# A change to a kernel

A Trainium2 kernel in Tile for eight cores. Each change is traced through the code before it is run; then its result is given, and at the end why.

## The inputs

From the reference program:

~~~python
kernel_name = 'mk_hybrid_d1_jaxref_r8_eeeca3'
~~~

The reference program's inputs, by name, type and shape, before any split over the cores:

~~~text
L0_attn_a_x: bfloat16 [4, 1024, 128]
L0_attn_a_wq: bfloat16 [128, 128]
L0_attn_a_aq: bfloat16 [16, 128]
L0_attn_a_bq: bfloat16 [128, 16]
L0_attn_a_wk: bfloat16 [128, 128]
L0_attn_a_ak: bfloat16 [16, 128]
L0_attn_a_bk: bfloat16 [128, 16]
L0_attn_a_wv: bfloat16 [128, 128]
L0_attn_a_av: bfloat16 [16, 128]
L0_attn_a_bv: bfloat16 [128, 16]
L0_attn_a_wo: bfloat16 [128, 128]
L0_attn_a_ao: bfloat16 [16, 128]
L0_attn_a_bo: bfloat16 [128, 16]
L0_attn_b_Wq: bfloat16 [128, 128]
L0_attn_b_bq: bfloat16 [128]
L0_attn_b_Wkd: bfloat16 [128, 64]
L0_attn_b_bkd: bfloat16 [64]
L0_attn_b_Wku: bfloat16 [32, 256]
L0_attn_b_bku: bfloat16 [256]
L0_attn_b_Wo: bfloat16 [128, 128]
L0_attn_b_bo: bfloat16 [128]
L0_ffn_router_w: bfloat16 [8, 128]
L0_ffn_w1: bfloat16 [8, 512, 128]
L0_ffn_w2: bfloat16 [8, 128, 512]
~~~

## The kernel

This version passes the check below.

~~~python
import math
import ml_dtypes
import numpy as np
import concourse.bass as bass
from concourse import mybir
BF = mybir.dt.bfloat16
F32 = mybir.dt.float32
U32 = mybir.dt.uint32
ACT = mybir.ActivationFunctionType
ALU = mybir.AluOpType
ET = mybir.EngineType
D = 128
H = 16
EPS = 1e-5
SCALE = 1.0 / math.sqrt(8.0)
KB = 1024
LOW, HIGH = 1e-20, 1e30
def input_shard_spec():
    return {"L0_attn_a_x": (("core_a", "core_b"), None, None)}
class Lane:
    def __init__(self):
        self.q = []
        self.due = 0.0
class Side:
    def __init__(self):
        self.lanes = [Lane(), Lane(), Lane()]
        self.now = 0.0
    def add(self, gen, lane=0):
        ln = self.lanes[lane]
        if not ln.q:
            ln.due = self.now
        ln.q.append(gen)
    def step(self, lane=0):
        ln = self.lanes[lane]
        while ln.q:
            try:
                ln.due = max(ln.due, self.now) + next(ln.q[0])
                return True
            except StopIteration:
                ln.q.pop(0)
        return False
    def advance(self, dt):
        self.now += dt
        for i, ln in enumerate(self.lanes):
            while ln.q and ln.due <= self.now:
                self.step(i)
    def ahead(self, dt):
        ln = self.lanes[0]
        while ln.q and ln.due <= self.now + dt:
            self.step(0)
    def until(self, cond):
        while not cond():
            if not self.step(1) and not self.step(0):
                assert self.step(2)
    def drain(self):
        while self.step(0) or self.step(1) or self.step(2):
            pass
def kernel(tc, ins, outs):
    nc = tc.nc
    out = outs[0]
    groups = [list(range(8))]
    bf = ml_dtypes.bfloat16
    eye = np.eye(128, dtype=bf)
    hm = np.zeros((128, 16), np.float32)
    for p in range(128):
        hm[p, p // 8] = 1.0
    kk = np.arange(128)[:, None]
    qq = np.arange(64)[None, :]
    dm = np.stack([(kk <= 2 * qq + p) for p in range(2)]).astype(bf)
    qp_np = np.stack([256.0 * np.arange(4)[None, :] + 2 * np.arange(128)[:, None] + a for a in range(2)])
    qp_d = nc.inline_tensor(qp_np.astype(np.float32), name="qp_c")
    ki_d = nc.inline_tensor(np.broadcast_to(np.arange(1024, dtype=np.float32), (128, 1024)).copy(), name="ki_c")
    eye_d = nc.inline_tensor(eye, name="eye_c")
    hm_d = nc.inline_tensor(hm, name="hm_c")
    dm_d = nc.inline_tensor(dm, name="dm_c")
    with (
        tc.sbuf_pool(name="cst", bufs=1) as cst,
        tc.sbuf_pool(name="wk", bufs=2) as wk,
        tc.sbuf_pool(name="pp", bufs=1) as pp,
        tc.psum_pool(name="ps", bufs=1) as ps,
    ):
        cnt = {"big": 0, "hp": 0, "y": 0}
        def big():
            i = cnt["big"] % 3
            cnt["big"] += 1
            return ps.tile([128, 1024], F32, name=f"big{i}", offset=i * 4 * KB)
        def hpt():
            i = cnt["hp"] % 2
            cnt["hp"] += 1
            return ps.tile([128, 1024], F32, name=f"hp{i}", offset=i * 4 * KB)
        def yt():
            i = cnt["y"] % 3
            cnt["y"] += 1
            return ps.tile([128, 2, 128], F32, name=f"y{i}", offset=(4 + i) * 2 * KB)
        def acct():
            return ps.tile([128, 2, H, 9], F32, name="acc", offset=12 * KB)
        def misc(shape, dt):
            return ps.tile(shape, dt, name="misc", offset=14 * KB)
        def pro(i, shape, dt):
            return ps.tile(shape, dt, name=f"pro{i}", offset=i * 2 * KB)
        SP, AC, PL = nc.sync, nc.scalar, nc.gpsimd
        xin = ins["L0_attn_a_x"]
        xk = cst.tile([128, 8, D], BF, name="xk")
        xv = xin[0].rearrange("(k p) d -> p k d", p=128)
        ident = cst.tile([128, 128], BF, name="ident")
        a4 = [cst.tile([64, 128], BF, name=f"a4_{i}") for i in range(2)]
        b4 = [cst.tile([128, 2, 32], BF, name=f"b4_{i}") for i in range(2)]
        w4 = cst.tile([128, 4, 128], BF, name="w4")
        hmt = cst.tile([128, 16], F32, name="hmt")
        dmt = cst.tile([128, 64], BF, name="dmt")
        xo = cst.tile([128, 4, D], BF, name="xo")
        warm = cst.tile([128, 512], BF, name="warm")
        names = ["q", "k", "v", "o"]
        for b in b4:
            nc.vector.memset(b[:], 0.0)
        nc.vector.memset(warm[:], 0.0)
        def ld(eng, dst, src):
            eng.dma_start(out=dst, in_=src)
        def ldw(eng, i):
            ld(eng, w4[:, i, :], ins[f"L0_attn_a_w{names[i]}"][:, :])
        def lda(eng, i):
            ld(eng, a4[i // 2][32 * (i % 2) : 32 * (i % 2) + 16, :], ins[f"L0_attn_a_a{names[i]}"][:, :])
        def ldb(eng, i):
            ld(eng, b4[i // 2][:, i % 2, 0:16], ins[f"L0_attn_a_b{names[i]}"][:, :])
        par_pe = nc.tensor.partition_id() % 2
        nc.scalar.preload_act_table_set("natural_log_exp_and_others")
        ld(SP, xk[:, 0:4, :], xv[:, 0:4, :])
        ld(AC, ident[:], eye_d[:, :])
        ldb(PL, 0)
        ldb(PL, 1)
        ld(SP, xk[:, 4:8, :], xv[:, 4:8, :])
        ldw(SP, 0)
        lda(AC, 0)
        ldw(SP, 1)
        lda(AC, 1)
        ld(SP, hmt[:], hm_d[:, :])
        ldb(PL, 2)
        ldb(PL, 3)
        ldw(SP, 2)
        lda(AC, 2)
        par = nc.sync.partition_id() % 2
        ld(SP, dmt[:], dm_d[bass.ds(par, 1), :, :].rearrange("a p f -> p (a f)"))
        ldw(SP, 3)
        lda(SP, 3)
        xov = xin[0].rearrange("(t p a) d -> a p t d", p=128, a=2)
        ld(SP, xo[:], xov[bass.ds(par, 1)].rearrange("a p t d -> (a p) t d"))
        qpos = cst.tile([128, 4], F32, name="qpos")
        ld(SP, qpos[:], qp_d[bass.ds(par, 1), :, :].rearrange("a p t -> p (a t)"))
        rw = cst.tile([8, 128], BF, name="rw")
        ld(SP, rw[:], ins["L0_ffn_router_w"][:, :])
        w1t = cst.tile([128, 1, 4096], BF, name="w1t")
        w2t = cst.tile([128, 4, 1024], BF, name="w2t")
        nc.sync.dma_start_transpose(out=w1t[:], in_=ins["L0_ffn_w1"][:, :, :].rearrange("e f d -> (e f) d"))
        nc.sync.dma_start_transpose(out=w2t[:], in_=ins["L0_ffn_w2"][:, :, :].rearrange("e d f -> (e d) f"))
        wqb = cst.tile([128, 128], BF, name="wqb")
        ld(SP, wqb[:], ins["L0_attn_b_Wq"][:, :])
        wkd = cst.tile([128, 64], BF, name="wkd")
        ld(SP, wkd[:], ins["L0_attn_b_Wkd"][:, :])
        wku = cst.tile([65, 256], BF, name="wku")
        ld(SP, wku[0:32, :], ins["L0_attn_b_Wku"][:, :])
        ld(SP, wku[32:64, :], ins["L0_attn_b_Wku"][:, :])
        ld(SP, wku[64:65, :], ins["L0_attn_b_bku"][None, :])
        wob = cst.tile([128, 128], BF, name="wob")
        ld(SP, wob[:], ins["L0_attn_b_Wo"][:, :])
        bqb = cst.tile([128, 1], BF, name="bqb")
        ld(SP, bqb[:], ins["L0_attn_b_bq"][:, None])
        bkb = cst.tile([128, 1], BF, name="bkb")
        ld(SP, bkb[:], ins["L0_attn_b_bku"][0:128][:, None])
        bkd = cst.tile([64, 1], BF, name="bkd")
        ld(SP, bkd[:], ins["L0_attn_b_bkd"][:, None])
        bob = cst.tile([1, 128], BF, name="bob")
        ld(SP, bob[:], ins["L0_attn_b_bo"][None, :])
        ones1 = cst.tile([1, 128], BF, name="ones1")
        mhalf = cst.tile([128, 8], F32, name="mhalf")
        econ = cst.tile([128, 2], F32, name="econ")
        iot = cst.tile([128, 8], F32, name="iot")
        bkdf = cst.tile([64, 1], F32, name="bkdf")
        ones128 = cst.tile([128, 128], BF, name="ones128")
        cxs = cst.tile([128, 4, H, 8], BF, name="cxs")
        okc = cst.tile([128, 4], BF, name="okc")
        oks = cst.tile([128, 8, 4], BF, name="oks")
        okn = cst.tile([1, 1], F32, name="okn")
        redo_u = cst.tile([1, 1], U32, name="redo_u")
        xTs = [cst.tile([128, 256], BF, name=f"xT{i}") for i in range(2)]
        combs = [cst.tile([128, 2, 8], F32, name=f"comb{i}") for i in range(2)]
        bkbf = cst.tile([128, 1], F32, name="bkbf")
        epst = cst.tile([128, 1], F32, name="epst")
        p0 = [pp.tile([128, 4, 256], BF, name=f"p0_{i}") for i in range(4)]
        p1 = [pp.tile([128, 4, 256], BF, name=f"p1_{i}") for i in range(3)]
        p2 = [pp.tile([128, 8, 128], BF, name=f"p2_{i}") for i in range(2)]
        p3 = [pp.tile([128, 16, 128], BF, name=f"p3_{i}") for i in range(1)]
        va = [cst.tile([128, 8, H, 9], BF, name=f"va{i}") for i in range(2)]
        qm = cst.tile([128, H, 512], BF, name="qm")
        kt = [cst.tile([128, 8, 128], BF, name=f"kt{i}") for i in range(2)]
        xr = [cst.tile([128, 2, D], F32, name=f"xr{i}") for i in range(2)]
        gla = [cst.tile([64, 8, 256], BF, name=f"gla{i}") for i in range(2)]
        gl = [cst.tile([65, 4, 64, 2], BF, name=f"gl{i}") for i in range(2)]
        x3 = [cst.tile([128, 2, D], F32, name=f"x3_{i}") for i in range(2)]
        bT = [cst.tile([64, 128], BF, name=f"bT{i}") for i in range(2)]
        weff = cst.tile([128, 4, 128], BF, name="weff")
        rT = cst.tile([128, 8], BF, name="rT")
        xnT = cst.tile([128, 1024], BF, name="xnT")
        qt = cst.tile([128, 512], BF, name="qt")
        sched = tc.manual_schedule(engines={ET.PE, ET.Activation, ET.DVE, ET.Pool})
        sched.__enter__()
        nc.vector.memset(epst[:], EPS)
        nc.gpsimd.memset(va[0][:, :, :, 8:9], 1.0)
        for t in p1:
            nc.gpsimd.memset(t[:, :, 0:64], 0.0)
        for t in p3:
            nc.gpsimd.memset(t[:, :, 0:64], 0.0)
        def init_late():
            nc.gpsimd.memset(mhalf[:], -0.5)
            nc.gpsimd.memset(econ[:], math.e)
            for e in range(8):
                nc.gpsimd.memset(iot[:, e : e + 1], float(e))
            nc.gpsimd.memset(va[1][:, :, :, 8:9], 1.0)
            for g in gl:
                nc.gpsimd.memset(g[64:65], 1.0)
            nc.gpsimd.memset(ones1[:], 1.0)
            nc.gpsimd.tensor_copy(bkdf[:], bkd[:])
            nc.gpsimd.tensor_copy(bkbf[:], bkb[:])
            nc.gpsimd.memset(ones128[:], 1.0)
        lnt = []
        for g in range(2):
            lnt.append((
                cst.tile([128, 4, 6], F32, name=f"sta{g}"), cst.tile([128, 4, 2], F32, name=f"mva{g}"),
                cst.tile([128, 4], F32, name=f"rsa{g}"), cst.tile([128, 4, D], BF, name=f"xna{g}"),
            ))
        def ln_stats(g):
            st, mv, rs, xn = lnt[g]
            for t in range(4):
                nc.vector.bn_stats(st[:, t, :], xk[:, 4 * g + t, :])
                if t:
                    nc.vector.bn_aggr(mv[:, t - 1, :], st[:, t - 1, :])
                yield
            nc.vector.bn_aggr(mv[:, 3, :], st[:, 3, :])
        def ln_rstd(g):
            st, mv, rs, xn = lnt[g]
            nc.scalar.activation(rs[:], mv[:, :, 1], ACT.Ln, bias=epst[:])
            nc.scalar.activation(rs[:], rs[:], ACT.Exp, scale=-0.5)
        def ln_norm(g, t):
            st, mv, rs, xn = lnt[g]
            nc.vector.tensor_scalar(
                xn[:, t, :], xk[:, 4 * g + t, :], mv[:, t, 0:1], rs[:, t : t + 1], op0=ALU.subtract, op1=ALU.mult
            )
        def weights_a(i, pt):
            k = 32 * (i % 2)
            nc.tensor.matmul(pt, lhsT=w4[:, i, :], rhs=ident[:], start=True, stop=False)
            nc.tensor.matmul(
                pt, lhsT=a4[i // 2][k : k + 16, :], rhs=bT[i // 2][k : k + 16, :], start=False, stop=True
            )
        def q_proj(g, pt):
            nc.tensor.matmul(
                pt, lhsT=weff[:, 0, :],
                rhs=xnT[:, 512 * g : 512 * g + 512].rearrange("p (j a) -> p a j", a=2)[
                    :, bass.ds(par_pe, 1), :
                ].rearrange("p a j -> p (a j)"),
                start=True, stop=True,
            )
        def mask_q(src, h0, h1, half):
            for h in range(h0, h1):
                nc.vector.tensor_scalar(
                    qm[:, h, 256 * half : 256 * half + 256], src, hmt[:, h : h + 1], None, op0=ALU.mult
                )
        def mask_pool(src, h0, h1, half):
            nc.gpsimd.tensor_tensor(
                qm[:, h0:h1, 256 * half : 256 * half + 256],
                src.unsqueeze(1).to_broadcast([128, h1 - h0, 256]),
                hmt[:, h0:h1].unsqueeze(2).to_broadcast([128, h1 - h0, 256]), op=ALU.mult,
            )
        def v_proj(g, pt):
            for k in range(4):
                nc.tensor.matmul(
                    pt[:, k, :], lhsT=xnT[:, 128 * (4 * g + k) : 128 * (4 * g + k) + 128], rhs=weff[:, 2, :],
                    start=True, stop=True,
                )
        def b_t(i, pt):
            nc.tensor.matmul(pt, lhsT=b4[i][:].rearrange("p a b -> p (a b)"), rhs=ident[:], start=True, stop=True)
        wm = pro(6, [128, 512], F32)
        def warmup(n):
            for i in range(n):
                nc.tensor.matmul(wm[:, 0:128], lhsT=warm[:, 0:128], rhs=warm[:, 0:128], start=True, stop=True)
        warmup(30)
        list(ln_stats(0))
        ln_rstd(0)
        ls1 = ln_stats(1)
        next(ls1)
        next(ls1)
        bps = pro(0, [64, 128], F32)
        b_t(0, bps[:])
        nc.scalar.mul(bT[0][:], bps[:], 1.0 / 16.0)
        wps = [pro(i, [128, 128], F32) for i in (1, 2, 3)]
        for i in range(2):
            weights_a(i, wps[i][:])
        warmup(4)
        nc.scalar.copy(weff[:, 0, :], wps[0][:])
        nc.scalar.copy(weff[:, 1, :], wps[1][:])
        tp = pro(4, [128, 4, 128], BF)
        for t in range(4):
            ln_norm(0, t)
            nc.tensor.transpose(tp[:, t, :], lnt[0][3][:, t, :], ident[:])
            warmup(1)
        list(ls1)
        nc.vector.tensor_copy(xnT[:, 0:512], tp[:].rearrange("p n f -> p (n f)"))
        bps = pro(0, [64, 128], F32)
        b_t(1, bps[:])
        nc.scalar.mul(bT[1][:], bps[:], 1.0 / 16.0)
        warmup(6)
        qp = pro(5, [128, 256], F32)
        q_proj(0, qp[:])
        kp = misc([128, 512], F32)
        nc.tensor.matmul(kp[:], lhsT=weff[:, 1, :], rhs=xnT[:, 0:512], start=True, stop=True)
        weights_a(2, wps[2][:])
        nc.vector.tensor_copy(qt[:, 0:256], qp[:])
        nc.scalar.copy(kt[0][:, 0:4, :].rearrange("p k s -> p (k s)"), kp[:])
        nc.scalar.copy(weff[:, 2, :], wps[2][:])
        ln_rstd(1)
        warmup(3)
        mask_pool(qt[:, 0:256], 12, 16, 0)
        done = set()
        vp = misc([128, 4, 128], F32)
        v_proj(0, vp)
        nc.scalar.copy(va[0][:, 0:4, :, 0:8], vp[:].rearrange("p k (h d) -> p k h d", h=H))
        def startup2():
            yield 0.4
            tp = misc([128, 4, 128], BF)
            for t in range(0, 4, 2):
                ln_norm(1, t)
                ln_norm(1, t + 1)
                yield 0.7
            for t in range(4):
                nc.tensor.transpose(tp[:, t, :], lnt[1][3][:, t, :], ident[:])
            yield 0.5
            nc.vector.tensor_copy(xnT[:, 512:1024], tp[:].rearrange("p n f -> p (n f)"))
            yield 0.7
            qp = misc([128, 256], F32)
            q_proj(1, qp[:])
            yield 0.4
            nc.vector.tensor_copy(qt[:, 256:512], qp[:])
            for h in range(8, 16, 4):
                mask_pool(qt[:, 256:512], h, h + 4, 1)
            yield 0.3
            kp = misc([128, 512], F32)
            nc.tensor.matmul(kp[:], lhsT=weff[:, 1, :], rhs=xnT[:, 512:1024], start=True, stop=True)
            yield 0.5
            nc.vector.tensor_copy(kt[0][:, 4:8, :].rearrange("p k s -> p (k s)"), kp[:])
            yield 0.5
            vp = misc([128, 4, 128], F32)
            v_proj(1, vp)
            for h in range(0, 4, 2):
                mask_q(qt[:, 256:512], h, h + 2, 1)
                state["qa"] += 2
                yield 0.3
            nc.vector.tensor_copy(va[0][:, 4:8, :, 0:8], vp[:].rearrange("p k (h d) -> p k h d", h=H))
            done.add("kv1")
            for h in range(4, 8, 2):
                yield 0.5
                mask_q(qt[:, 256:512], h, h + 2, 1)
                state["qa"] += 2
            init_late()
            yield 0.6
            wps = misc([128, 128], F32)
            weights_a(3, wps[:])
            yield 0.6
            nc.vector.tensor_copy(weff[:, 3, :], wps[:])
            yield 0.6
            rps = misc([128, 8], F32)
            nc.tensor.matmul(rps[:], lhsT=rw[:], rhs=ident[0:8, 0:8], start=True, stop=True)
            yield 0.6
            nc.vector.tensor_copy(rT[:], rps[:])
            yield 0.3
        pc = [0, 0, 0, 0]
        def diag_units(half):
            u = []
            for r in range(4):
                nh = (4, 4, 8, 16)[r]
                for g in range(16 // nh):
                    u.append((half, 4 * half + r, r, range(nh * g, nh * g + nh)))
            return u
        def full_units():
            return [(1, kb, None, range(4 * g, 4 * g + 4)) for g in range(4) for kb in range(4)]
        def exact(ktt, vat):
            kio = wk.tile([128, 1024], F32, name="kio", bufs=1)
            nc.sync.dma_start(out=kio[:], in_=ki_d[:, :])
            with tc.For_i(0, 4, 1) as t:
                with tc.For_i(0, 16, 1) as h:
                    sc = wk.tile([128, 1024], F32, name="xsc", bufs=1)
                    nc.vector.tensor_scalar(
                        sc[:], kio[:], qpos[:, bass.ds(t, 1)], -1e30, op0=ALU.is_gt, op1=ALU.mult
                    )
                    ql = qm[:, bass.ds(h, 1), bass.ds(t * 128, 128)].rearrange("p a n -> p (a n)")
                    for c in range(2):
                        sp = misc([128, 512], F32)
                        nc.tensor.matmul(
                            sp[:], lhsT=ql, rhs=ktt[:, 4 * c : 4 * c + 4, :].rearrange("p k s -> p (k s)"),
                            start=True, stop=True,
                        )
                        nc.vector.tensor_tensor(
                            sc[:, 512 * c : 512 * c + 512], sp[:], sc[:, 512 * c : 512 * c + 512], op=ALU.add
                        )
                    m = wk.tile([128, 2], F32, name="xm", bufs=1)
                    nc.vector.tensor_reduce(m[:, 0:1], sc[:], axis=mybir.AxisListType.X, op=ALU.max)
                    nc.vector.tensor_scalar(m[:, 0:1], m[:, 0:1], -SCALE, None, op0=ALU.mult)
                    pr = wk.tile([128, 1024], BF, name="xp", bufs=1)
                    nc.scalar.activation(
                        pr[:], sc[:], ACT.Exp, scale=SCALE, bias=m[:, 0:1], accum_out=m[:, 1:2]
                    )
                    tp = misc([128, 8, 128], BF)
                    for k in range(8):
                        nc.tensor.transpose(tp[:, k, :], pr[:, 128 * k : 128 * k + 128], ident[:])
                    prT = wk.tile([128, 8, 128], BF, name="xpT", bufs=1)
                    nc.vector.tensor_copy(prT[:], tp[:])
                    op = misc([128, 8], F32)
                    for k in range(8):
                        nc.tensor.matmul(
                            op[:], lhsT=prT[:, k, :],
                            rhs=vat[:, k, bass.ds(h, 1), 0:8].rearrange("p a d -> p (a d)"),
                            start=(k == 0), stop=(k == 7),
                        )
                    nc.vector.reciprocal(m[:, 1:2], m[:, 1:2])
                    nc.vector.tensor_scalar(
                        cxs[:, bass.ds(t, 1), bass.ds(h, 1), :].rearrange("p a b d -> p (a b d)"), op[:],
                        m[:, 1:2], None, op0=ALU.mult,
                    )
        def fill(pt, n):
            for i in range(n):
                nc.tensor.matmul(pt[:, 0:128], lhsT=warm[:, 0:128], rhs=warm[:, 0:128], start=True, stop=True)
        def attention(ktt, vat, side, after, before, before_av=lambda unit: None):
            units = diag_units(0) + full_units() + diag_units(1)
            n_u = len(units)
            sps, pts, accs = {}, {}, {}
            def views(u, sp):
                half, kb, r, heads = u
                nh = len(heads)
                if r == 1:
                    v = sp[:].rearrange("p (b f) -> p b f", b=2)[:, :, 0:384].rearrange("p b (j n) -> p b j n", j=2)
                    return v, (lambda j: v[:, j // 2, j % 2, :])
                v = sp[:].rearrange("p (j n) -> p j n", j=nh)
                return v, (lambda j: v[:, j, :])
            def scores(i):
                half, kb, r, heads = units[i]
                n = 256 if r is None else 256 - 64 * r
                before(i, units[i])
                sp = sps[i] = big()
                _, sv = views(units[i], sp)
                hi = 256 * half + 256
                if i == 0 and state["n"]:
                    fill(sp, 14)
                for j, h in enumerate(heads):
                    nc.tensor.matmul(sv(j), lhsT=ktt[:, kb, :], rhs=qm[:, h, hi - n : hi], start=True, stop=True)
            def softexp(i):
                half, kb, r, heads = units[i]
                nh = len(heads)
                sp = sps.pop(i)
                v, _ = views(units[i], sp)
                ty = r or 0
                pool = (p0, p1, p2, p3)[ty]
                pt = pts[i] = pool[pc[ty] % len(pool)]
                pc[ty] += 1
                if ty == 1:
                    o = pt[:, :, 64:256].rearrange("p (b j) n -> p b j n", b=2)
                    dg = pt[:, :, 64:128]
                elif ty == 3:
                    o = pt[:, :, 64:128]
                    dg = o
                else:
                    o = pt[:]
                    dg = pt[:, :, 0:64]
                nc.scalar.activation(o, v, ACT.Exp, scale=SCALE)
                if r is not None:
                    nc.vector.tensor_tensor(
                        dg, dg, dmt[:].unsqueeze(1).to_broadcast([128, nh, 64]), op=ALU.mult
                    )
            def av(i):
                half, kb, r, heads = units[i]
                pt = pts.pop(i)
                before_av(units[i])
                last = i + 1 == n_u or units[i + 1][0] != half
                first = half not in accs
                if first:
                    accs[half] = acct()
                acc = accs[half]
                for j, h in enumerate(heads):
                    if (r or 0) < 2:
                        blocks = [(0, pt[:, j, 0:128]), (1, pt[:, j, 128:256])]
                    else:
                        blocks = [(1, pt[:, j, :])]
                    for t, ap in blocks:
                        nc.tensor.matmul(
                            acc[:, t, h, :], lhsT=ap, rhs=vat[:, kb, h, :],
                            start=first, stop=last, skip_group_check=True,
                        )
                        first = False
                if last:
                    after(half, acc)
            cnt["big"] = 0
            scores(0)
            scores(1)
            for i in range(n_u):
                dt = 0.24 if units[i][2] == 1 else 0.3
                softexp(i)
                side.advance(dt)
                if i + 2 < n_u:
                    scores(i + 2)
                side.advance(dt)
                if i >= 1:
                    av(i - 1)
                if i == n_u - 4:
                    state["stop"] = True
                if i == n_u - 2:
                    fill(big(), 8)
                side.advance(dt)
            fill(big(), 14)
            av(n_u - 1)
        def post_attn(n, half, acc, wo_ap, res, bias):
            rc = wk.tile([128, 2, H, 1], F32, name="rc")
            nc.vector.reciprocal(rc[:], acc[:, :, :, 8:9])
            cx = wk.tile([128, 2, H, 8], BF, name="cx")
            nc.vector.tensor_tensor(
                cx[:], acc[:, :, :, 0:8], rc[:].to_broadcast([128, 2, H, 8]), op=ALU.mult
            )
            rcs[half] = rc
            return project(half, cx[:], wo_ap, res, bias)
        def range_check(n, half, rc):
            yield 2.5
            ok = wk.tile([128, 2, H, 1], F32, name="ok")
            nc.vector.tensor_scalar(ok[:], rc[:], 1.0 / LOW, None, op0=ALU.is_le)
            nc.vector.scalar_tensor_tensor(ok[:], rc[:], 1.0 / HIGH, ok[:], op0=ALU.is_ge, op1=ALU.mult)
            with nc.allow_low_precision("zeros and ones"):
                nc.vector.tensor_reduce(
                    okc[:, 2 * n + half : 2 * n + half + 1], ok[:].rearrange("p t h o -> p (t h o)"),
                    axis=mybir.AxisListType.X, op=ALU.min,
                )
            if n and half:
                done.add("checked")
            yield 0.1
        def project(half, cx, wo_ap, res, bias):
            yield 0.7
            tp = misc([128, 2, 128], BF)
            for t in range(2):
                nc.tensor.transpose(tp[:, t, :], cx[:, t].rearrange("p h d -> p (h d)"), ident[:])
            yield 0.33
            cT = wk.tile([128, 2, 128], BF, name="cT")
            nc.vector.tensor_copy(cT[:], tp[:])
            yield 0.33
            yp = misc([128, 2, 128], F32)
            for t in range(2):
                if bias is not None:
                    nc.tensor.matmul(yp[:, t, :], lhsT=ones1[:], rhs=bias, start=True, stop=False)
                nc.tensor.matmul(yp[:, t, :], lhsT=cT[:, t, :], rhs=wo_ap, start=bias is None, stop=True)
            yield 0.4
            nc.vector.tensor_tensor(xr[half][:], yp[:], res, op=ALU.add)
            yield 0.34
        def ln_T(xt, dst, tag):
            st = wk.tile([128, 2, 6], F32, name=f"st{tag}")
            mv = wk.tile([128, 2, 2], F32, name=f"mv{tag}")
            rs = wk.tile([128, 2], F32, name=f"rs{tag}")
            xn = wk.tile([128, 2, D], BF, name=f"xn{tag}")
            for t in range(2):
                nc.vector.bn_stats(st[:, t, :], xt[:, t, :])
            for t in range(2):
                nc.vector.bn_aggr(mv[:, t, :], st[:, t, :])
            nc.vector.tensor_scalar(rs[:], mv[:, :, 1], EPS, None, op0=ALU.add)
            nc.gpsimd.tensor_tensor(rs[:], rs[:], mhalf[:, 0:2], op=ALU.pow)
            yield 1.75
            for t in range(2):
                nc.vector.tensor_scalar(
                    xn[:, t, :], xt[:, t, :], mv[:, t, 0:1], rs[:, t : t + 1], op0=ALU.subtract, op1=ALU.mult
                )
            yield 0.68
            tp = misc([128, 2, 128], BF)
            for t in range(2):
                nc.tensor.transpose(tp[:, t, :], xn[:, t, :], ident[:])
            yield 0.35
            nc.vector.tensor_copy(dst, tp[:].rearrange("p n f -> p (n f)"))
            yield 0.35
        def pre_moe(half, box):
            xT, comb = xTs[half], combs[half]
            yield from ln_T(xr[half], xT[:], "m")
            box.append(xT)
            lp = misc([128, 2, 8], F32)
            for t in range(2):
                nc.tensor.matmul(lp[:, t, :], lhsT=xT[:, 128 * t : 128 * t + 128], rhs=rT[:], start=True, stop=True)
            yield 0.35
            mx = wk.tile([128, 2, 8], F32, name="mx")
            ix = wk.tile([128, 2, 8], U32, name="ix")
            dd = wk.tile([128, 2], F32, name="dd")
            ed = wk.tile([128, 2], F32, name="ed")
            for t in range(2):
                nc.vector.max(mx[:, t, :], lp[:, t, :])
            nc.vector.tensor_tensor(dd[:], mx[:, :, 1], mx[:, :, 0], op=ALU.subtract)
            nc.gpsimd.tensor_tensor(ed[:], econ[:], dd[:], op=ALU.pow)
            for t in range(2):
                nc.vector.max_index(ix[:, t, :], mx[:, t, :], lp[:, t, :])
            side.add(gates(mx, ix, ed, comb, box, 2.4 if half else 0.7), 1)
            if half in rcs:
                side.add(range_check(state["n"], half, rcs.pop(half)), 1)
            yield 0.1
        def gates(mx, ix, ed, comb, box, wait):
            yield wait
            ixf = wk.tile([128, 2, 8], F32, name="ixf")
            nc.vector.tensor_copy(ixf[:], ix[:])
            o1 = wk.tile([128, 2, 8], F32, name="o1")
            oh = wk.tile([128, 2, 8], F32, name="oh")
            ib = iot[:].unsqueeze(1).to_broadcast([128, 2, 8])
            nc.vector.tensor_tensor(o1[:], ib, ixf[:, :, 0:1].to_broadcast([128, 2, 8]), op=ALU.is_equal)
            nc.vector.tensor_tensor(oh[:], ib, ixf[:, :, 1:2].to_broadcast([128, 2, 8]), op=ALU.is_equal)
            yield 0.5
            g = wk.tile([128, 2, 2], F32, name="g")
            nc.vector.tensor_tensor(oh[:], oh[:], ed[:].unsqueeze(2).to_broadcast([128, 2, 8]), op=ALU.mult)
            nc.vector.tensor_scalar(g[:, :, 1], ed[:], 1.0, None, op0=ALU.add)
            nc.vector.tensor_tensor(o1[:], o1[:], oh[:], op=ALU.add)
            nc.vector.reciprocal(g[:, :, 0], g[:, :, 1])
            yield 0.4
            nc.vector.tensor_tensor(comb[:], o1[:], g[:, :, 0:1].to_broadcast([128, 2, 8]), op=ALU.mult)
            box.append(comb)
            yield 0.2
        def add_expert(y, half, e, last):
            for t in range(2):
                dst = xr[half][:, t, :]
                if e == 7:
                    dst = x3[half][:, t, :] if last is None else last[half][t][:]
                nc.vector.scalar_tensor_tensor(
                    dst, y[:, t, :], combs[half][:, t, e : e + 1], xr[half][:, t, :], op0=ALU.mult, op1=ALU.add
                )
        hpre = [cst.tile([128, 1024], F32, name=f"hpre{i}") for i in range(6)]
        def early(n, pre):
            for g in range(6):
                if state["stop"]:
                    return
                state["busy"] = True
                for c2 in range(2):
                    hp = misc([128, 512], F32)
                    for c in range(2):
                        f0 = 512 * g + 256 * c2 + 128 * c
                        nc.tensor.matmul(
                            hp[:, 256 * c : 256 * c + 256], lhsT=w1t[:, 0, f0 : f0 + 128], rhs=xTs[0][:],
                            start=True, stop=True,
                        )
                    yield 0.4
                    nc.vector.tensor_copy(hpre[g][:, 512 * c2 : 512 * c2 + 512], hp[:])
                    if c2:
                        pre[g] = hpre[g]
                        state["busy"] = False
                    yield 0.65
        def moe(pre, side, at_half, last=None):
            hps, hts, ys = dict(pre), {}, {}
            def mm1(g):
                half, e = g // 8, g % 8
                if g in hps:
                    return
                hps[g] = hpt()
                side.until(lambda: boxes[half])
                for c in range(4):
                    nc.tensor.matmul(
                        hps[g][:, 256 * c : 256 * c + 256],
                        lhsT=w1t[:, 0, 512 * e + 128 * c : 512 * e + 128 * c + 128],
                        rhs=xTs[half][:], start=True, stop=True,
                    )
            def mm2(g):
                half, e = g // 8, g % 8
                hT = hts.pop(g)
                y = ys[g] = yt()
                for t in range(2):
                    if t:
                        side.advance(0.2)
                    for c in range(4):
                        nc.tensor.matmul(
                            y[:, t, :], lhsT=hT[:, c, 128 * t : 128 * t + 128], rhs=w2t[:, c, 128 * e : 128 * e + 128],
                            start=(c == 0), stop=(c == 3),
                        )
            def combine(g):
                half, e = g // 8, g % 8
                y = ys.pop(g)
                side.until(lambda: len(boxes[half]) > 1)
                add_expert(y, half, e, last)
                if g == 7:
                    at_half()
            for g in range(16):
                hp = hps.pop(g)
                hT = hts[g] = wk.tile([128, 4, 256], BF, name="hT", bufs=3)
                nc.scalar.activation(hT[:], hp[:].rearrange("p (c n) -> p c n", c=4), ACT.Gelu)
                if g == 15 and last is None:
                    nc.scalar.preload_act_table_set("exp_and_others")
                side.advance(0.2)
                if 8 <= g < 14:
                    mm1(g + 2)
                side.advance(0.2)
                if g < 8:
                    side.ahead(0.7)
                mm2(g)
                if g in (1, 2):
                    mm1(len(pre) + g - 1)
                if len(pre) <= g < 8:
                    mm1(g + 2)
                side.advance(0.2)
                for k in range(g - 2, g if g > 3 else g - 1):
                    if k in ys:
                        combine(k)
                if g == 7:
                    combine(7)
                side.advance(0.2)
            combine(15)
        pair_v = nc.gpsimd.partition_id() // 2
        side = Side()
        state = {"masks": 0, "kv": 0, "qa": 0, "stop": False, "busy": False, "va": 0, "n": 0, "pool": 0}
        rcs = {}
        def latent(half):
            x3T = wk.tile([128, 256], BF, name="x3T")
            yield from ln_T(x3[half], x3T[:], "b")
            pr = misc([128, 512], F32)
            lp, qps = pr[0:64, 0:256], pr[:, 256:512]
            nc.tensor.matmul(lp, lhsT=wkd[:], rhs=x3T[:], start=True, stop=True)
            nc.tensor.matmul(qps, lhsT=wqb[:], rhs=x3T[:], start=True, stop=True)
            yield 0.35 if half else 2.0
            gm = wk.tile([64, 256], BF, name="gm")
            qtb = wk.tile([128, 256], BF, name="qtb")
            def exchange():
                nc.scalar.activation(gm[:], lp, ACT.Gelu, bias=bkdf[:])
                cm = tc.collective(replica_groups=groups, shared_outs=[gla[half][:]], sems=1)
                cc = cm.__enter__()
                (recv,) = cc.sems
                n = cc.remote_dma_broadcast_einops(gla[half][:], gm[:], remote_sem=recv, repeat="R p f -> S p R f")
                cc.wait_inc(recv, n, acquire=[gla[half][:]])
                cm.__exit__(None, None, None)
            def kv():
                nc.gpsimd.tensor_copy(
                    gl[half][0:64].rearrange("p k s a -> p a k s"),
                    gla[half][:].rearrange("p (c a) (k s) -> p c a k s", a=2, s=64)[
                        :, bass.ds(pair_v, 1)
                    ].rearrange("p c a k s -> p (c a) k s"),
                )
                mask_pool(qtb[:], 12, 16, half)
                state["pool"] += 1
                yield 0.6
                kps = misc([128, 512], F32)
                nc.tensor.matmul(
                    kps[:], lhsT=wku[0:64, 0:128], rhs=gl[half][0:64].rearrange("p k s a -> p (k s a)"),
                    start=True, stop=True,
                )
                yield 0.6 if half else 0.0
                dst = kt[1][:, 4 * half : 4 * half + 4, :].rearrange("p k s -> p (k s)")
                nc.vector.tensor_scalar(dst, kps[:], bkbf[:, 0:1], None, op0=ALU.add)
                state["kv"] += 1
                yield 3.0 if half else 1.6
                vps = misc([128, 4, 128], F32)
                for k in range(4):
                    nc.tensor.matmul(
                        vps[:, k, :], lhsT=gl[half][:, k].rearrange("p s a -> p (s a)"), rhs=wku[:, 128:256],
                        start=True, stop=True,
                    )
                yield 0.5
                nc.vector.tensor_copy(
                    va[1][:, 4 * half : 4 * half + 4, :, 0:8], vps[:].rearrange("p k (h d) -> p k h d", h=H)
                )
                state["va"] += 1
                yield 0.6
            def queries():
                nc.vector.tensor_scalar(qtb[:], qps, bqb[:, 0:1], None, op0=ALU.add)
                side.add(masks(half, qtb), 1)
                yield 0.1
            if half:
                yield from queries()
                exchange()
                fill(misc([128, 128], F32), 30)
                yield 2.0
            else:
                exchange()
                yield from queries()
                yield 1.5
            yield from kv()
        def masks(half, qtb):
            for h in range(0, 12, 2):
                yield 0.4
                while h > 2 and not state["kv"]:
                    yield 0.05
                mask_q(qtb[:], h, h + 2, half)
                state["masks"] += 2
        om = [[cst.tile([128, 128], BF, name=f"om{i}{t}") for t in range(2)] for i in range(2)]
        ob = [[cst.tile([128, 8, 128], BF, name=f"ob{i}{t}") for t in range(2)] for i in range(2)]
        ov = out.rearrange("c (t p a) d -> t p c (a d)", p=128, a=2)
        def output(half, flags=False):
            if flags:
                side.until(lambda: "checked" in done)
            outs_ = [ob[half][t][:] for t in range(2)] + ([oks[:]] if flags else [])
            cm = tc.collective(replica_groups=groups, shared_outs=outs_, sems=len(outs_))
            cc = cm.__enter__()
            if flags:
                n = cc.remote_dma_broadcast_einops(oks[:], okc[:], remote_sem=cc.sems[2], repeat="R p f -> S p R f")
                cc.wait_inc(cc.sems[2], n, acquire=[oks[:]])
            for t in range(2):
                n = cc.remote_dma_broadcast_einops(
                    ob[half][t][:], om[half][t][:], remote_sem=cc.sems[t], repeat="R p f -> S p R f"
                )
            for t in range(2):
                cc.wait_inc(cc.sems[t], n, acquire=[ob[half][t][:]])
            cm.__exit__(None, None, None)
            yield 0.5
            for t in range(2):
                eng = nc.scalar if half and t else nc.sync
                eng.dma_start(
                    out=ov[2 * half + t], in_=ob[half][t][:].rearrange("p (c a) d -> p c (a d)", a=2)
                )
            yield 0.5
        def redo():
            def experts(half, last):
                for e in range(8):
                    hT = wk.tile([128, 4, 256], BF, name="hT", bufs=3)
                    for c2 in range(2):
                        hp = misc([128, 512], F32)
                        for c in range(2):
                            f0 = 512 * e + 256 * c2 + 128 * c
                            nc.tensor.matmul(
                                hp[:, 256 * c : 256 * c + 256], lhsT=w1t[:, 0, f0 : f0 + 128], rhs=xTs[half][:],
                                start=True, stop=True,
                            )
                        nc.scalar.activation(
                            hT[:, 2 * c2 : 2 * c2 + 2, :], hp[:].rearrange("p (c n) -> p c n", c=2), ACT.Gelu
                        )
                    y = yt()
                    for t in range(2):
                        for c in range(4):
                            nc.tensor.matmul(
                                y[:, t, :], lhsT=hT[:, c, 128 * t : 128 * t + 128],
                                rhs=w2t[:, c, 128 * e : 128 * e + 128], start=(c == 0), stop=(c == 3),
                            )
                    add_expert(y, half, e, last)
            for half in range(2):
                mask_pool(qt[:, 256 * half : 256 * half + 256], 0, 16, half)
            for n in range(2):
                exact(kt[n], va[n])
                for half in range(2):
                    cx = cxs[:, 2 * half : 2 * half + 2]
                    if n:
                        side.add(project(half, cx, wob[:], x3[half][:], bob[:]))
                    else:
                        side.add(project(half, cx, weff[:, 3, :], xo[:, 2 * half : 2 * half + 2, :], None))
                    side.add(pre_moe(half, []))
                    side.drain()
                    experts(half, om if n else None)
                if n == 0:
                    for half in range(2):
                        side.add(latent(half))
                        side.drain()
            for half in range(2):
                side.add(output(half))
                side.drain()
        side.add(startup2())
        boxes, pre = [[], []], {}
        def after_a(half, acc):
            side.add(post_attn(0, half, acc, weff[:, 3, :], xo[:, 2 * half : 2 * half + 2, :], None))
            side.add(pre_moe(half, boxes[half]))
            if half == 0:
                side.add(early(0, pre))
        def before_a(i, unit):
            half, kb, r, heads = unit
            if i < 2:
                mask_q(qt[:, 0:256], 4 * i, 8 * i + 4, 0)
            if half == 1:
                side.until(lambda: state["qa"] >= min(heads[-1] + 1, 8) and (r is None or "kv1" in done))
        attention(kt[0], va[0], side, after_a, before_a)
        side.until(lambda: not state["busy"])
        moe(pre, side, lambda: side.add(latent(0)))
        side.until(lambda: state["masks"] >= 4)
        side.add(latent(1))
        boxes, pre = [[], []], {}
        state["stop"] = False
        state["n"] = 1
        def after_b(half, acc):
            side.add(post_attn(1, half, acc, wob[:], x3[half][:], bob[:]))
            side.add(pre_moe(half, boxes[half]))
            if half == 0:
                side.add(early(1, pre))
        def before_b(i, unit):
            half, kb, r, heads = unit
            side.until(lambda: state["masks"] >= 12 * half + min(heads[-1] + 1, 12))
            side.until(lambda: heads[-1] < 12 or state["pool"] > half)
            side.until(lambda: state["kv"] >= (1 if r is None else half + 1))
        def before_av(unit):
            half, kb, r, heads = unit
            side.until(lambda: state["va"] >= (1 if r is None else half + 1))
        attention(kt[1], va[1], side, after_b, before_b, before_av)
        side.until(lambda: not state["busy"])
        moe(pre, side, lambda: side.add(output(0, True)), om)
        side.drain()
        side.add(output(1))
        side.drain()
        fp = yt()
        nc.tensor.matmul(
            fp[:, 0, 0:32], lhsT=ones128[:], rhs=oks[:].rearrange("p r n -> p (r n)"), start=True, stop=True
        )
        nc.vector.tensor_reduce(okn[:], fp[0:1, 0, 0:32], axis=mybir.AxisListType.X, op=ALU.min)
        nc.vector.tensor_scalar(redo_u[:], okn[:], 127.5, None, op0=ALU.is_lt)
        flag = nc.values_load(redo_u[0:1, 0:1], min_val=0, max_val=1)
        with tc.If(flag != 0):
            redo()
        sched.__exit__(None, None, None)
~~~

## The check

Each version is built for the chip and then run in the instruction-level simulator with its race detector on. The run must end, and the outputs must be finite and agree with the reference within bounds. A version can fail by a data race, a semaphore race, a deadlock, NaN or inf, wrong values, a read of memory that it has not written, or a refusal by the build. The simulator fills memory that was never written with NaN and refuses most reads of bytes that still belong to an earlier tile. Tile gives a tile its slot at its first write; tiles of one tag take their slots in the order in which the code first writes them, while other ready work may be reordered; a deadlock over slots is found when the kernel is built. The race detector takes semaphore waits and drains, with what follows from them, as order. Queue order serves between TensorE's matmuls and transposes, except in the row-tile case below; on another engine it does not order a compute instruction's write after an earlier compute instruction's read, whatever the distance. It also counts as data races, when nothing orders them, two engines on one PSUM bank and 32-partition quadrant, reads included; two matmuls from different row tiles of one tiling mode into one bank and quadrant; and two Pool instructions in which different Q7 cores both read or both write the same 16 partitions, the cores being counted from each operand's start partition. A wait on an engine's compute instruction covers its earlier compute instructions. Most reads of SBUF or PSUM bytes last written under another tensor's name are refused, padding included.

## Change 1, to the kernel above

~~~diff
--- before.py
+++ after.py
@@ -193,8 +193,7 @@
         qm = cst.tile([128, H, 512], BF, name="qm")
         kt = [cst.tile([128, 8, 128], BF, name=f"kt{i}") for i in range(2)]
         xr = [cst.tile([128, 2, D], F32, name=f"xr{i}") for i in range(2)]
-        gla = [cst.tile([64, 8, 256], BF, name=f"gla{i}") for i in range(2)]
-        gl = [cst.tile([65, 4, 64, 2], BF, name=f"gl{i}") for i in range(2)]
+        gla = [cst.tile([65, 8, 256], BF, name=f"gla{i}") for i in range(2)]
         x3 = [cst.tile([128, 2, D], F32, name=f"x3_{i}") for i in range(2)]
         bT = [cst.tile([64, 128], BF, name=f"bT{i}") for i in range(2)]
         weff = cst.tile([128, 4, 128], BF, name="weff")
@@ -215,7 +214,7 @@
             for e in range(8):
                 nc.gpsimd.memset(iot[:, e : e + 1], float(e))
             nc.gpsimd.memset(va[1][:, :, :, 8:9], 1.0)
-            for g in gl:
+            for g in gla:
                 nc.gpsimd.memset(g[64:65], 1.0)
             nc.gpsimd.memset(ones1[:], 1.0)
             nc.gpsimd.tensor_copy(bkdf[:], bkd[:])
@@ -702,7 +701,7 @@
                     combine(7)
                 side.advance(0.2)
             combine(15)
-        pair_v = nc.gpsimd.partition_id() // 2
+        pair_pe = nc.tensor.partition_id() // 2
         side = Side()
         state = {"masks": 0, "kv": 0, "qa": 0, "stop": False, "busy": False, "va": 0, "n": 0, "pool": 0}
         rcs = {}
@@ -718,25 +717,19 @@
             qtb = wk.tile([128, 256], BF, name="qtb")
             def exchange():
                 nc.scalar.activation(gm[:], lp, ACT.Gelu, bias=bkdf[:])
-                cm = tc.collective(replica_groups=groups, shared_outs=[gla[half][:]], sems=1)
+                cm = tc.collective(replica_groups=groups, shared_outs=[gla[half][0:64]], sems=1)
                 cc = cm.__enter__()
                 (recv,) = cc.sems
-                n = cc.remote_dma_broadcast_einops(gla[half][:], gm[:], remote_sem=recv, repeat="R p f -> S p R f")
-                cc.wait_inc(recv, n, acquire=[gla[half][:]])
+                n = cc.remote_dma_broadcast_einops(gla[half][0:64], gm[:], remote_sem=recv, repeat="R p f -> S p R f")
+                cc.wait_inc(recv, n, acquire=[gla[half][0:64]])
                 cm.__exit__(None, None, None)
             def kv():
-                nc.gpsimd.tensor_copy(
-                    gl[half][0:64].rearrange("p k s a -> p a k s"),
-                    gla[half][:].rearrange("p (c a) (k s) -> p c a k s", a=2, s=64)[
-                        :, bass.ds(pair_v, 1)
-                    ].rearrange("p c a k s -> p (c a) k s"),
-                )
-                mask_pool(qtb[:], 12, 16, half)
-                state["pool"] += 1
-                yield 0.6
+                lat = gla[half][:].rearrange("p (c a) (k s) -> p c a k s", a=2, s=64)[
+                    :, bass.ds(pair_pe, 1)
+                ].rearrange("p c a k s -> p (c a) k s").rearrange("p a k s -> p k s a")
                 kps = misc([128, 512], F32)
                 nc.tensor.matmul(
-                    kps[:], lhsT=wku[0:64, 0:128], rhs=gl[half][0:64].rearrange("p k s a -> p (k s a)"),
+                    kps[:], lhsT=wku[0:64, 0:128], rhs=lat[0:64],
                     start=True, stop=True,
                 )
                 yield 0.6 if half else 0.0
@@ -747,7 +740,7 @@
                 vps = misc([128, 4, 128], F32)
                 for k in range(4):
                     nc.tensor.matmul(
-                        vps[:, k, :], lhsT=gl[half][:, k].rearrange("p s a -> p (s a)"), rhs=wku[:, 128:256],
+                        vps[:, k, :], lhsT=lat[:, k], rhs=wku[:, 128:256],
                         start=True, stop=True,
                     )
                 yield 0.5
@@ -758,6 +751,8 @@
                 yield 0.6
             def queries():
                 nc.vector.tensor_scalar(qtb[:], qps, bqb[:, 0:1], None, op0=ALU.add)
+                mask_pool(qtb[:], 12, 16, half)
+                state["pool"] += 1
                 side.add(masks(half, qtb), 1)
                 yield 0.1
             if half:
~~~

### Trace

1. Hunks in order.
 - `gla` grows from 64 to 65 partitions and `gl` (two [65, 4, 64, 2] bf16 tiles) disappears.
 - `init_late` now memsets `gla` row 64 to 1.0 instead of `gl` row 64.
 - `pair_v` on Pool becomes `pair_pe` on TensorE.
 - `exchange` names `gla[half][0:64]` in `shared_outs`, in the broadcast and in `acquire`.
 - `kv` loses the Pool copy, the `mask_pool` call, the `pool` count and `yield 0.6`. It gains the view `lat`, which feeds `rhs=lat[0:64]` and `lhsT=lat[:, k]`.
 - `queries` gains `mask_pool` and the `pool` count.

2. Space. `gl` cost 4*64*2*2 = 1024 bytes per partition, twice. A `gla` tile costs 8*256*2 = 4096 bytes per partition whether it has 64 or 65 rows. The total falls by about 2 KiB, so no space refusal comes from here. A search for remaining uses of `gl` and `pair_v` covers `init_late` and `kv`. Both were edited, and no printed line still uses either name.

3. Does `lat` name the same numbers as `gl` did? The old copy set gl[p, k, s, a] = gla[p, 2c+a, 64k+s], with c the core's pair.
 - In `lat`, dim r splits as (c a) and f as (k s), c is cut to one value, (c a) is joined, and the order becomes p k s a.
 - The offset is 512c, with steps k = 64, s = 1, a = 256.
 - For core 0 c = 0, so element (k=0, s=0, a=1) is offset 256, which is rank 1 column 0. For core 5 c = 2, the base is 1024 and a=1 reads rank 5. For core 7 c = 3, the base is 1536, and the last element is 1536 + 256 + 192 + 63 = 2047, the last one of the row.
 - The values and bounds agree with the old copy.

4. Operand rule. Is a moving or stationary operand with inner step 256 and a register start legal?
 - The Trainium skill says partitions come from dim 0 only and every later dim is an element step in the partition. Here dim 0 steps one row, and the later steps stay inside the 2048-element row. The step of 256 fits 16 bits.
 - Dims k and s form one run of 256, so the moving operand is two free dims (1 × 256, 256 × 2) and the stationary one is (1 × 64, 256 × 2).
 - A register start on TensorE already appears: `q_proj` uses `bass.ds(par_pe, 1)` on `rhs`, and `exact` uses `bass.ds(h, 1)` in `ql`, an `lhsT`.

5. Shapes. `rhs=lat[0:64]` is [64, 4, 64, 2] where `kps[:]` is [128, 512], and `lhsT=lat[:, k]` is [65, 64, 2].
 - Element counts match: 4*64*2 = 512 moving columns and 64*2 = 128 stationary columns. The contractions are 64 with `wku[0:64]` and 65 with `wku[:, 128:256]`.
 - Every other matmul in the file flattens its operands to two dims. Here k, s, a cannot be flattened, since the last step is 256.
 - Whether the builder compares ranks or only counts is not printed, and the Trainium skill does not say. The skill does describe a matmul operand of three dims for DoubleRow, so rank two is not a rule of the engine. This stays the open doubt.

6. Output order. For `vps`, stationary column m = 2s + a lands on output partition m. For `kps`, column 128k + 2s + a lands in `kt[1][:, 4*half + k, 2s + a]`. Both are the orders that the flattened `gl` gave. Banks are unchanged: `misc` at 14 KB, 512 fp32, one bank.

7. Who writes the bytes that `lat` reads? Rows 0 to 63 come from the broadcast into `gla[half][0:64]`, all 8 ranks of 256 columns. Row 64 comes from `nc.gpsimd.memset(g[64:65], 1.0)`, which covers all 2048 columns, so any c finds ones. `init_late` is emitted in `startup2`, before phase a's experts, hence before `latent(0)`. Both writes go under the name `gla`. A peer's write to rows 0–63 touches no byte of row 64, so the memset and the arrivals do not conflict.

8. Is the arrival ordered before a TensorE read? The old reader of `gla` was on Pool. Now it is `kps`, then four `vps` matmuls. The wait is `cc.wait_inc(recv, n, acquire=[gla[half][0:64]])`, which declares the rows as written, and both views overlap them. The passing code hands an acquired tile to TensorE in the same form: `oks` is acquired in `output` and read by the `fp` matmul. So Tile orders the reader from the access, and the reader's engine does not matter.

9. Overwriting in `redo`. There peers send into `gla` again, and the earlier readers are now matmuls. `shared_outs=[gla[half][0:64]]` declares the write, and those reads are tracked accesses of the same tile, overlapping in rows 0–63. The collective's ready signal therefore depends on them. Its inside is not printed.

10. The moved `mask_pool`. It reads `qtb` on Pool after VectorE's write one line above; that is a tracked dependency.
 - It writes `qm[:, 12:16, 256*half : ...]`. `latent(0)` is added by `at_half`, when phase a's attention is fully emitted, so the old readers precede it in the code.
 - Its neighbours on Pool are the exchange (half 0, before; half 1, after) and the `pow` calls of `ln_T`. `qm` starts at partition 0, so each Q7 core keeps its own 16 partitions.
 - The removed Pool copy was the only Pool compute instruction touching `gla` rows 0–63, so no pair of Pool compute instructions is left unordered there.

11. Counts by hand. `state["pool"]` becomes 1 in `queries` of half 0 and 2 in half 1. `before_b` wants `state["pool"] > half` for heads above 11: 1 for half 0, 2 for half 1. Each increment stands after the `mask_pool` it announces, so no unit is emitted before its masks. `state["masks"]` and `state["kv"]` keep their places.

12. Deadlock. With `yield 0.6` gone, half 0 goes from `yield 1.5` straight to `kps`, which makes TensorE wait for remote data.
 - What the peers need to send is `gm`, from `lp`, whose matmul precedes `kps` on each core's TensorE. The ready signals need earlier accesses.
 - No instruction before the send needs anything after `kps`. The wait delays expert matmuls but closes no cycle.
 - `misc` users on lane 0 run one after another, and lane 1 (`gates`, `masks`, `range_check`) takes no `misc` tile, so the lost yield creates no bank cycle either.

13. Weighing. The values, coverage of row 64, counters and orders all close. The riskiest new access is TensorE's direct read of remotely written `gla` through `lat`, closed by `cc.wait_inc(recv, n, acquire=[gla[half][0:64]])`. The remaining risk is a builder refusal over the unflattened operands of step 5, which no printed line shows. The forecast is that the version should pass, with H as the likeliest failure.

Verdict before the run: it passes the check (chance of passing: 73 in 100).

### Result

The version was refused by the build.

~~~text
AssertionError: matmul: the stationary operand (lhsT) lowers to [[2048, 65], [1, 64], [256, 2]], which must be a [K, M] pattern with exactly one free dimension (got 3 dims including the partition dim); slice or rearrange lhsT so its free dims merge (the compiler back end: "RHS AP can only have one free dimension")
~~~

## Trying a fix

The message refuses a stationary operand lowered to [[2048, 65], [1, 64], [256, 2]]. That is `lhsT=lat[:, k]`: 65 rows of 2048 elements, 64 columns s with step 1, and two ranks a with step 256. Because s, the outer free dim, has step 1 and not 256 * 2, the free dims cannot merge, and exactly one is allowed. Step 5 left this open; step 4 wrongly counted two as legal. The removed copy had made (s a) contiguous in `gl`. Splitting by rank would put keys in order (a s), against `kt[1]` and the mask. The repair must keep order 2s + a without the Pool copy. `rhs=lat[0:64]` stands earlier in `kv` and was not refused, so `lat` can move while `wku[:, 128:256]` is stationary; four transposes then restore keys to partitions.

~~~diff
--- before.py
+++ after.py
@@ -738,10 +738,13 @@
                 state["kv"] += 1
                 yield 3.0 if half else 1.6
-                vps = misc([128, 4, 128], F32)
+                vtp = misc([128, 512], F32)
+                nc.tensor.matmul(vtp[:], lhsT=wku[:, 128:256], rhs=lat, start=True, stop=True)
+                yield 0.5
+                vT = wk.tile([128, 512], BF, name="vT", bufs=1)
+                nc.vector.tensor_copy(vT[:], vtp[:])
+                yield 0.5
+                vps = misc([128, 4, 128], BF)
                 for k in range(4):
-                    nc.tensor.matmul(
-                        vps[:, k, :], lhsT=lat[:, k], rhs=wku[:, 128:256],
-                        start=True, stop=True,
-                    )
+                    nc.tensor.transpose(vps[:, k, :], vT[:, 128 * k : 128 * k + 128], ident[:])
                 yield 0.5
                 nc.vector.tensor_copy(
~~~

Every stationary operand now has one free dim: 128 columns of `wku` or of `vT`. Column 128k + 2s + a of `vT` becomes partition 2s + a of block k, and bf16 rounding happens once, since the transpose is exact. `vT` adds 1 KiB per partition where `gl` freed 2 KiB; both PSUM tiles fit the `misc` bank. The remaining risk is the moving `lat` against a flat output, or TensorE's wait for arrivals, hidden until now by the refusal. Chance of passing: 72 in 100.

The patched version passed the check.

The pass confirms that `lat` may move with two free dims, against a flat output, and that keys return in order 2s + a. The patch cures the fault for the check (not run on a chip) and keeps the Pool copy out. It gives up `lat` as the stationary operand of V: one matmul and four transposes replace the four matmuls, and a VectorE copy and `vT` are added. No other printed `lhsT` needs mending.

## Why change 1 failed

The rule comes from the build's message: a stationary operand is a [K, M] pattern whose free dims merge into one. A moving operand is held to less, as the passing run shows. Before the change the Pool copy protected these lines: in `gl` [65, 4, 64, 2], a has step 1 and s step 2, so `rearrange("p s a -> p (s a)")` gave one run of 128 columns.

On a chip. The build refuses this version, so no program exists and nothing reaches a chip.

The trace in hindsight. Step 5 reached the operand and noticed that "Every other matmul in the file flattens its operands to two dims". It kept the doubt open but weakened it with the DoubleRow operand of three dims. That is a special perf mode with its own pattern and says nothing of an ordinary stationary operand.

Step 4 was the earlier slip. It wrote the stationary pattern as "(1 × 64, 256 × 2)" and closed on dim 0 and a 16-bit step, treating `lhsT` and `rhs` as under one rule. Its precedents, `q_proj` and `ql`, end in one free dim, so they support a register start but not two free dims.

Every `lhsT` in the kernel above has one free dim or is flattened to one, `b4[i][:].rearrange("p a b -> p (a b)")` among them. That, with the Pool copy that had made such a run for V, pointed to the refusal. Step 13 named a builder refusal over the operands of step 5 as the remaining risk and still forecast a pass. The passing run bears out the steps on values, arrival order and deadlock for the K side, which the patched version keeps as change 1 wrote it.

To carry over. When a change removes a copy and feeds a strided view to a matmul, compute the [step, count] list of the stationary operand and check that its free dims merge into one; the moving operand passed here with two.
